# A change to a kernel

A Trainium2 kernel in raw Bass. Each change is traced through the code before it is run; then its result is given, and at the end why.

## The inputs

From the reference program:

~~~python
kernel_name = 'mk_metaformer_d1_conv_nchw128_r2_260359'
_drawn_inputs = setup_inputs
def setup_inputs(seed: int=0):
    np.random.seed(seed)
    _w = jnp.asarray
    def _rec_inputs():
        import jax
        import jax.numpy as jnp
        _gk = jax.random.key(seed)
        x = -0.0001636 + 1 * jax.random.normal(jax.random.fold_in(_gk, 1), (16, 64, 112, 112), jnp.float32)
        return x
    x = _rec_inputs()
    def _L0_conv_setup():
        import jax, jax.numpy as jnp
        import numpy as np
        key = jax.random.key(seed)
        k1, k2, k3 = jax.random.split(key, 3)
        B, C, H, W = (16, 64, 112, 112)
        x = jax.random.normal(k1, (B, C, H, W), dtype=jnp.float32)
        fan_in = 2 * 3 * 3
        bound = 1.0 / np.sqrt(fan_in)
        conv_w = jax.random.uniform(k2, (1, 2, 3, 3), jnp.float32, -bound, bound)
        conv_b = jax.random.uniform(k3, (1,), jnp.float32, -bound, bound)
        return {'x': x, 'conv_w': conv_w, 'conv_b': conv_b}
    _L0_conv_all = _L0_conv_setup()
    _L0_conv_in = {k: v for k, v in _L0_conv_all.items() if k in ('conv_w', 'conv_b')}
    del _L0_conv_all
    def _L0_ffn_setup():
        import jax, jax.numpy as jnp
        import numpy as np
        B, N, D, C, E, K = (8, 4096, 64, 64, 8, 2)
        key = jax.random.key(seed)
        k0, k1, k2 = jax.random.split(key, 3)
        x = jax.random.normal(k0, (B, N, D), dtype=jnp.float32)
        router_w = jax.random.normal(k1, (D, E), dtype=jnp.float32) * 0.05
        router_b = jnp.zeros((E,), dtype=jnp.float32)
        expert_w = jax.random.normal(k2, (E, D, C), dtype=jnp.float32) * (1.0 / np.sqrt(D))
        expert_b = jnp.zeros((E, C), dtype=jnp.float32)
        return {'x': x, 'router_w': router_w, 'router_b': router_b, 'expert_w': expert_w, 'expert_b': expert_b}
    _L0_ffn_all = _L0_ffn_setup()
    _L0_ffn_in = {k: v for k, v in _L0_ffn_all.items() if k in ('router_w', 'router_b', 'expert_w', 'expert_b')}
    del _L0_ffn_all
    return {'x': x, 'L0_conv_conv_w': _L0_conv_in['conv_w'], 'L0_conv_conv_b': _L0_conv_in['conv_b'], 'L0_ffn_router_w': _L0_ffn_in['router_w'], 'L0_ffn_router_b': _L0_ffn_in['router_b'], 'L0_ffn_expert_w': _L0_ffn_in['expert_w'], 'L0_ffn_expert_b': _L0_ffn_in['expert_b']}
def setup_inputs(seed=0):
    import zlib
    import numpy as np
    out = dict(_drawn_inputs(seed))
    spreads = {'L0_ffn_router_b': (0.0, 0.1), 'L0_ffn_expert_b': (0.0, 0.1)}
    factors = {}
    for name, (base, spread) in spreads.items():
        noise = np.random.default_rng([zlib.crc32(name.encode()), seed]).standard_normal(out[name].shape)
        drawn = base * np.exp(spread * noise) if base else spread * noise
        out[name] = jnp.asarray(drawn.astype(out[name].dtype))
    for name, factor in factors.items():
        out[name] = (out[name] * factor).astype(out[name].dtype)
    return out
~~~

## The kernel

This version passes the check below. Parts that the changes do not touch are left out, as marked.

~~~python
from contextlib import ExitStack
import numpy as np
import concourse.bass as bass
from concourse import mybir
F32 = mybir.dt.float32
BF16 = mybir.dt.bfloat16
F16 = mybir.dt.float16
ALU = mybir.AluOpType
ACT = mybir.ActivationFunctionType
AX = mybir.AxisListType
B, CH, H, W = 16, 64, 112, 112
E = 8
P = 128
PAIRS = B // 2
ROWS = 8
STEPS = H // ROWS
TOK = ROWS * W
HALF = TOK // 2
GRP = 4
NGRP = ROWS // GRP
KT = E // 2
UNITS = 2 * KT
LN = E + 2
T1N = CH + LN
CC = P + CH + 1
XA = 7
EARLY = 6
JOIN = 6
ACT_STEPS = 7
QUADS = 4
LAG = 2
QN = 2 * E + 2
SB = 64
G_LO = 5
QB, QA, QM = G_LO, 2 * E, 2 * E + 1
BLOCK, AGAIN = QB + E, QB
PN = 2 * BLOCK
SR = SB + 2 * PN
D_PAIR = (0, 1, 3, 0, 1, 3)
P_PAIR = 2
ND, NP = 6, 2
D_PLACE = (1, 2, 4, 5, 6, 8)
# ... lines 43 to 56 stand in the diff
    return e if e < G_LO else E + e
def part_col(col):
    return col if col < AGAIN else BLOCK + col - AGAIN
def constant_arrays():
    f = np.zeros((P, CC + 3 * W + E + P + 2), np.float32)
    for b in range(2):
        lo = b * CH
        f[lo:lo + CH, lo:lo + CH] = np.eye(CH) - 1.0 / CH
        f[lo:lo + CH, P:P + CH] = np.eye(CH) - 1.0 / CH
    f[:, P + CH] = 1.0 / CH
    o = CC
    for kw in range(3):
# ... lines 69 to 75 stand in the diff
    f[:, o + P] = 1.0
    for part in range(2):
        for b in range(2):
            row = b * SB + part * PN
            f[row + part_col(QM), o + b * CH:o + (b + 1) * CH] = -1.0
            low = slice(row + part_col(QB), row + part_col(QB) + E)
            f[low, o + P], f[low, o + P + 1] = -1.0, 1.0
    g = np.zeros((P, (KT + 2) * P), np.float32)
    for part in range(2):
        for b in range(2):
            row = b * SB + part * PN
            for k in range(KT):
                for e in range(2):
                    lo = k * P + e * CH
                    g[row + part_col(gate_col(2 * k + e)), lo:lo + CH] = 1.0
            g[row + part_col(QA), KT * P + b * CH:KT * P + (b + 1) * CH] = 1.0
    g[:, (KT + 1) * P:] = np.eye(P)
    return f, g
def gated_expert_program(nc, x, conv_w, conv_b, router_w, router_b, expert_w, expert_b, const_f, const_g, out):
    xv = x.rearrange("(q b) c h w -> q (b c) (h w)", b=2)
    ov = out.rearrange("(q b) c h w -> q (b c) (h w)", b=2)
    with ExitStack() as ctx:
# ... lines 98 to 103 left out
        cf = sb("cf", [P, CC + 3 * W + E + P + 2])
        cg = sb("cg", [P, (KT + 2) * P], F16)
# ... lines 106 to 108 left out
        centre_one = cf[:, P:P + CH]
        mean_col = cf[:, P + CH:CC]
        shift = [cf[0:W, CC + kw * W:CC + (kw + 1) * W] for kw in range(3)]
        prio_c = CC + 3 * W
        prio_in = cf[0:W, prio_c:prio_c + E]
        bias_c = prio_c + E
# ... lines 115 to 117 left out
        cg_load = gx_flat[:, 0:(KT + 2) * P]
        wst = gx_flat[:, (KT + 2) * P:(KT + 2) * P + KT * CH]
        ident = cg[0:W, (KT + 1) * P:(KT + 1) * P + W]
        rhs1 = sb("rhs1", [P, T1N])
        wr = sb("wr", [P, E])
        wc = sb("wc", [P, KT * CH])
# ... lines 124 to 127 left out
        prio = sb("prio", [W, E], BF16)
        brb = sb("brb", [W, E])
# ... lines 130 to 133 left out
        xct = sb("xct", [W, 2, 2 * ROWS, CH])
        sq = sb("sq", [W, 2 * ROWS, CH])
        early_l = sb("early_l", [W, EARLY * ROWS, 2, LN])
        early_s = sb("early_s", [W, 2, EARLY * ROWS * 2])
        logit_mean = sb("logit_mean", [W, H, 2, LN])
        stats = sb("stats", [W, 2, 2 * H])
        pooled = sb("pooled", [W, 2, 2, H + 2])
        r1 = sb("r1", [W, 2 * H])
        sig = sb("sig", [W, 2 * H])
        avm = sb("avm", [W, 2, 2 * H])
        av, am = avm[:, 0, :], avm[:, 1, :]
        e = sb("e", [W, 2 * H])
        p = sb("p", [W, 2 * H])
        u = sb("u", [W, 2 * H])
        gap = sb("gap", [W, 2 * H])
        rho = sb("rho", [W, 2 * H])
        top = sb("top", [W, 2 * H])
        top2 = sb("top2", [W, 2 * H])
        part_sum, r2, v2 = gap, gap, top2
        key_max = sb("key_max", [W, 2 * H], BF16)
        g1 = sb("g1", [W, 2 * H])
        g2 = sb("g2", [W, 2 * H])
        lg = sb("lg", [W, 2 * H, E])
        band_part = lg[:, :, :].rearrange("w n e -> w (n e)")[:, 0:W]
        dl = sb("dl", [W, 2 * H, E])
        key = sb("key", [W, 2 * H, E], BF16)
        oh1 = sb("oh1", [W, 2 * H, E], BF16)
        ge = sb("ge", [W, 2 * H, E], BF16)
        oh2 = sb("oh2", [W, 2 * H, E], BF16)
        q = sb("q", [W, H, 2 * QN])
# ... lines 164 to 171 left out
        gb = ps("gb", [P, 4, 512])
        moe = ps("moe", [P, 2, 512])
        tm = ps("tm", [P, 2, 512])
        conv_out = tm[0:W, 0, 0:2 * H]
        turn_out = tm[:, 1, :].bitcast(F16)
# ... lines 177 to 180 left out
        setup_dve = sem("setup_dve")
# ... lines 182 to 189 left out
        maxed = sem("maxed")
        summed = sem("summed")
        joined = sem("joined")
        b_act = sem("b_act")
        b_dve = sem("b_dve")
        b_pool = sem("b_pool")
        b_norm = sem("b_norm")
        pool_squared = sem("pool_squared")
        convolved = sem("convolved")
# ... lines 199 to 214 left out
        def at(r, first, per, n):
            return (r - first) * per + n
        def due(count):
            return count > 0
        def a_at(r, per_step, step, n):
            if r >= PAIRS:
                return PAIRS * STEPS * per_step
            return at(r, 0, per_step * STEPS, per_step * step + n)
        def b_at(r, per_round, n):
            return at(r, 1, per_round, n)
        def c_at(r, per_step, v, n):
            return at(r, 2, per_step * STEPS, per_step * v + n)
        def slot_at(r, v, add):
            return at(r, 2, add * STEPS // 2, add * (v // 2 + 1))
        def on(r, v):
            return 0 <= (r - 2) * STEPS + v < PAIRS * STEPS
        JOINS = 2
        b_sem = {B_DVE: b_dve, B_NORM: b_norm, B_POOL: b_pool, B_ACT: b_act}
# ... lines 233 to 238 left out
        def summed_at(r, step, g):
            if r == 0:
                return NGRP * step + g + 1
            return NGRP * STEPS + step + (step + 1) // 2 + 1 + (1 - step % 2 if g == 1 else 0)
        def b_done(eng, r, ops, name):
            if due(count := b_at(r, len(ops), ops.index(name) + 1)):
                eng.wait_ge(b_sem[ops], count)
        def centre_pairs(r):
            early = [moe, gb[:, 0:2, :], gb[:, 2:4, :], tm]
            return [tm] if r >= 2 else early[0:4 - r]
        def centre_pair(r, step, g):
            pairs = centre_pairs(r)
            pair = pairs[(NGRP * step + g) % len(pairs)]
            return pair[0:W, :, 0:GRP * T1N].rearrange("w b (j n) -> w b j n", j=GRP)
        def read_out(eng, r, step, g):
            if due(count := a_at(r, NGRP, step, g)):
                eng.wait_ge(centred_out, count)
        def logits_at(step):
            return (early_l, step * ROWS) if step < EARLY else (logit_mean, step * ROWS)
        def stats_at(step):
            n = step % STEPS
            return (early_s if n < EARLY else stats), 2 * ROWS * n
# ... lines 261 to 268 left out
        by_image = "w (h b) -> w b h"
        first, second = slice(0, H), slice(H, 2 * H)
        def wide(t, rows=slice(0, 2 * H)):
            return t[:, rows].unsqueeze(2).to_broadcast([W, rows.stop - rows.start, E])
        prios = prio[:, :].unsqueeze(1).to_broadcast([W, H, E])
        block = ctx.enter_context(nc.Block())
        @block.sync
        def _(sp):
            sp.dma_start(cf[:, :], const_f).then_inc(ld_first, 16)
            sp.dma_start(wr[0:CH, :], router_w).then_inc(ld_first, 16)
            sp.dma_start(wr[CH:P, :], router_w).then_inc(ld_first, 16)
# ... lines 280 to 282 left out
            def load_xd(r, pairs, v):
# ... lines 284 to 287 left out
                for b in range(2):
                    src = xv[bass.ds(pair, 1), b * CH:(b + 1) * CH, cols].rearrange("a p t -> p (a t)")
                    for half in range(2):
                        sp.dma_start(xd[half * CH:(half + 1) * CH, v % 2, b, :], src).then_inc(ld_xd[v % 2], 16)
# ... lines 292 to 303 left out
            def loads_a(r, pair, steps):
                for step in steps:
                    if due(count := a_at(r, NGRP, step - XA + 1, 0)):
# ... lines 307 to 323 left out
            for dst, src in (
                (cg_load, const_g),
                (wst.rearrange("p (k c) -> p k c", k=KT), expert_w.rearrange("(k e) d c -> (e d) k c", e=2)),
                (cwb[:, :], conv_w.rearrange("o c h w -> o (c h w)").to_broadcast([W, 18])),
                (cb[:, :], conv_b.rearrange("(o n) -> o n", o=1).to_broadcast([W, 1])),
                (brb[:, :], router_b.rearrange("(o n) -> o n", o=1).to_broadcast([W, E])),
# ... lines 330 to 332 left out
            for part in range(2):
                for b in range(2):
                    for first_row in (QB, part_col(QB)):
                        row = b * SB + part * PN + first_row
                        col = bias_c + b * CH
                        sp.dma_start(cf[row:row + E, col:col + CH], expert_b).then_inc(ld_bias, 16)
# ... lines 339 to 349 left out
        def _(pe):
            pe.wait_ge(ld_first, FIRST_LOADS)
            pe.matmul(gb[:, 1, 0:E], centre, wr[:, :], start=True, stop=True)
            pe.matmul(gb[:, 2, 0:1], centre, mean_col, start=True, stop=True).then_inc(setup_pe, 1)
            pe.wait_ge(setup_dve, 1)
            def centre_rows(r, step, g):
                if g == 0:
                    if due(count := at(r, 0, STEPS // XA * 16, (step // XA + 1) * 16)):
# ... lines 358 to 366 left out
                if step == 2 and g == 1 and r >= 2:
                    b_done(pe, r, B_ACT, "sig")
                pair = centre_pair(r, step, g)
                for j in range(GRP):
                    row = g * GRP + j
                    for b in range(2):
                        chans = slice(b * CH, (b + 1) * CH)
# ... lines 374 to 388 left out
            def spread(v, k, c, slot):
                for b in range(2):
                    rows = slice(b * SB, b * SB + 2 * PN)
                    last = pe.matmul(gb[:, 2 * slot + b, 0:HALF], cg[rows, k * P:(k + 1) * P],
                                     s[rows, v % 2, c * HALF:(c + 1) * HALF], start=True, stop=True)
                return last
            def spread_for_dve(r, v, i):
# ... lines 396 to 398 left out
                elif i == 3:
                    if due(count := c_at(r, NP, v, 2)):
                        pe.wait_ge(gate_out, count)
                else:
                    before = {1: 0, 2: 2, 4: 3, 5: 5}[i]
                    if due(count := c_at(r, ND, v, before)):
# ... lines 405 to 416 left out
            def spread_a1(r, step, v, A, Bp):
# ... lines 418 to 421 left out
                if Bp and step == 2:
                    b_done(pe, r, B_ACT, "sig")
                for c in range(2):
                    for b in range(2):
                        last = pe.matmul(tm[b * CH:(b + 1) * CH, c, 0:HALF],
                                         cg[0:SR, KT * P + b * CH:KT * P + (b + 1) * CH],
                                         s[0:SR, v % 2, c * HALF:(c + 1) * HALF], start=True, stop=True)
                last.then_inc(a1_spread, 1)
            def biases(r, v, c):
                if due(count := c_at(r, 2, v - 1, c + 1)):
                    pe.wait_ge(final, count)
                for b in range(2):
                    pe.matmul(moe[b * CH:(b + 1) * CH, c, 0:HALF], bw[:, b * CH:(b + 1) * CH],
                              s[0:SR, v % 2, c * HALF:(c + 1) * HALF],
                              start=True, stop=False, skip_group_check=True)
            def experts(u, k, c):
                for b in range(2):
                    last = pe.matmul(moe[b * CH:(b + 1) * CH, c, 0:HALF], wc[:, k * CH:(k + 1) * CH],
                                     gx[:, u, b, :], start=False, stop=(k == KT - 1), skip_group_check=True)
                last.then_inc(mixed, 1)
            def experts_of_dve(r, v, i):
                if due(count := c_at(r, ND, v, i + 1)):
                    pe.wait_ge(scaled_d, count)
                experts(i, D_PAIR[i], i // 3)
            def experts_of_pool(r, v, j):
                if due(count := c_at(r, NP, v, j + 1)):
# ... lines 448 to 454 stand in the diff
                    pe.wait_ge(a1_out, count)
                if due(count := c_at(r, 1, 3 - LAG, 1)):
                    pe.wait_ge(s_ready, count)
                for n in range(6):
                    ch, kh = n // 3, n % 3
                    last = pe.matmul(conv_out.rearrange("w (b h) -> w b h", b=2), band[:, n, :],
                                     pooled[:, ch, :, kh:kh + H], start=(n == 0), stop=(n == 5))
                last.then_inc(convolved, 1)
            def expert_weights():
                pe.wait_ge(ld_const, LOADS)
                read_out(pe, 1, 0, 0)
                pe.matmul(tm[:, 1, 0:KT * CH], centre, wst, start=True, stop=True).then_inc(setup_pe, 1)
            def early_body(r, Bp):
                for step in range(STEPS):
                    for g in range(NGRP):
                        centre_rows(r, step, g)
                    if Bp and step == 2:
                        pe.wait_ge(setup_pool, POOL_SETUP)
                        convolve(r, False)
                        expert_weights()
            def body(r, A, Bp, steps=STEPS):
                for step in range(steps):
# ... lines 477 to 500 left out
                    if Bp and step == 2:
# ... lines 502 to 504 left out
                    if ahead:
                        spread_a1(r, step, v + 1, A, Bp)
                    if cur:
                        biases(r, v, 1)
                        experts_of_dve(r, v, 3)
                    if cur:
                        spread_for_dve(r, v, 5)
                    if ahead:
                        spread_for_dve(r, v + 1, 0)
                    if A:
                        centre_rows(r, step, 1)
                    if cur:
                        experts_of_dve(r, v, 4)
                        experts_of_pool(r, v, 1)
            early_body(0, False)
            early_body(1, True)
            pe.wait_ge(setup_dve, 2)
            body(2, True, True)
            for r in range(3, PAIRS):
                body(r, True, True)
            body(PAIRS, False, True)
            body(PAIRS + 1, False, False)
            body(PAIRS + 2, False, False, LAG + 1)
        @block.vector
        def _(dve):
            dve.memset(ones[:, :], 1.0)
            dve.wait_ge(ld_first, FIRST_LOADS)
# ... lines 532 to 538 stand in the diff
                    dve.wait_ge(centred_out, count)
                to, lo = stats_at(step)
                if step == 0 and g == 0:
                    if due(count := at(r, 0, JOINS, 0)):
                        dve.wait_ge(joined, count)
                cols = slice(2 * GRP * g, 2 * GRP * (g + 1))
                dve.tensor_reduce(to[:, 0, lo + cols.start:lo + cols.stop], xct[:, step % 2, cols, :], AX.X, ALU.max) \
                   .then_inc(maxed, 1)
            def channel_sum(r, step, g):
                if r == 0 and step >= ACT_STEPS:
                    dve.wait_ge(pool_squared, NGRP * (step - ACT_STEPS) + g + 1)
                else:
                    dve.wait_ge(squared, squared_at(r, step, 2 * (g + 1)))
                to, lo = stats_at(step)
                cols = slice(2 * GRP * g, 2 * GRP * (g + 1))
                dve.tensor_reduce(to[:, 1, lo + cols.start:lo + cols.stop], sq[:, cols, :], AX.X, ALU.add) \
                   .then_inc(summed, 1)
            def scale_unit(r, v, i):
                c = i // 3
                if i == 0:
                    if due(count := slot_at(r, v, 64)):
                        dve.wait_ge(ld_xd[v % 2], count)
# ... lines 561 to 565 left out
                dve.tensor_tensor(gx[:, i, :, :], gb[:, 2 * slot:2 * slot + 2, 0:HALF],
                                  xd[:, v % 2, :, c * HALF:(c + 1) * HALF], ALU.mult).then_inc(scaled_d, 1)
            def finish(r, v, c):
# ... lines 569 to 577 left out
                dve.tensor_tensor(ot[:, sl, cols], moe[:, c, 0:HALF], tt[:, sl, cols], ALU.add).then_inc(final, 1)
            def own(r, name):
                b_done(dve, r, B_DVE, name)
            def largest(to, of, rows):
                return dve.tensor_reduce(to[:, rows], of[:, rows, :], AX.X, ALU.max)
            def at_top(of, t, rows):
                return dve.tensor_tensor(ge[:, rows, :], of[:, rows, :], wide(t, rows), ALU.is_ge)
            def largest_key(r, h, again, rows):
                own(r, f"ge{again}_{h}")
                dve.tensor_tensor(key[:, rows, :], ge[:, rows, :], prios, ALU.mult).then_inc(b_dve, 1)
                own(r, f"key{again}_{h}")
                largest(key_max, key, rows).then_inc(b_dve, 1)
            def first_expert(r, h):
                rows = (first, second)[h]
                b_done(dve, r, B_ACT, f"wide_{h}")
                dve.tensor_tensor(oh1[:, rows, :], prios, ge[:, rows, :], ALU.is_equal).then_inc(b_dve, 1)
                own(r, f"oh1_{h}")
                dve.scalar_tensor_tensor(out=dl[:, rows, :], in0=oh1[:, rows, :], scalar=-BIG, in1=lg[:, rows, :],
                                         op0=ALU.mult, op1=ALU.add).then_inc(b_dve, 1)
            def second_logit(r, h):
                rows = (first, second)[h]
                own(r, f"dl_{h}")
                largest(top2, dl, rows).then_inc(b_dve, 1)
                own(r, f"top2_{h}")
                dve.tensor_tensor(gap[:, rows], top2[:, rows], top[:, rows], ALU.subtract).then_inc(b_dve, 1)
            def second_expert(r, h):
                rows = (first, second)[h]
                b_done(dve, r, B_ACT, f"wide2_{h}")
                dve.tensor_tensor(oh2[:, rows, :], prios, ge[:, rows, :], ALU.is_equal).then_inc(b_dve, 1)
            def half_router(r, h, place):
                rows = (first, second)[h]
                if place == 0:
                    b_done(dve, r, B_POOL, f"bias_{h}")
                    largest(top, lg, rows).then_inc(b_dve, 1)
                elif place == 1:
                    own(r, f"top_{h}")
                    at_top(lg, top, rows).then_inc(b_dve, 1)
                elif place == 2:
                    largest_key(r, h, "", rows)
                elif place == 3:
                    first_expert(r, h)
                elif place == 4:
                    second_logit(r, h)
                elif place == 5:
                    own(r, f"top2_{h}")
                    at_top(dl, top2, rows).then_inc(b_dve, 1)
                elif place == 6:
# ... lines 625 to 665 stand in the diff
                dve.scalar_tensor_tensor(out=v2[:, :], in0=av, scalar=1.0, in1=part_sum[:, :],
                                         op0=ALU.add, op1=ALU.mult).then_inc(b_dve, 1)
            def scale(r):
                own(r, "r2")
                if due(count := b_at(r, len(B_POOL), 0)):
                    dve.wait_ge(b_pool, count)
                dve.scalar_tensor_tensor(out=rho[:, :], in0=av, scalar=1.0, in1=r2[:, :],
                                         op0=ALU.add, op1=ALU.mult).then_inc(b_dve, 1)
            def gate(r, step, late):
# ... lines 675 to 696 stand in the diff
                elif place >= 20:
                    half_router(r, 1, place - 20)
            def early_body(r, Bp):
                for step in range(STEPS):
                    channel_max(r, step, 0)
                    if step > 0 and (not Bp or step % 2 == 1):
                        channel_sum(r, step - 1, 1)
                    if step == 0 and Bp:
                        channel_sum(r - 1, STEPS - 1, 1)
                    if Bp:
# ... lines 707 to 713 stand in the diff
                        gate(r, step, True)
            def body(r, A, Bp, steps=STEPS):
                for step in range(steps):
                    v = step - LAG
                    cur, ahead = on(r, v), on(r, v + 1)
                    if Bp:
                        gate(r, step, False)
                    if cur:
                        scale_unit(r, v, 1)
                    if on(r, v - 1):
                        finish(r, v - 1, 1)
                    if cur:
                        scale_unit(r, v, 2)
                        scale_unit(r, v, 3)
                    if A:
                        channel_max(r, step, 0)
                    if Bp:
                        gate(r, step, True)
                    if cur:
                        scale_unit(r, v, 4)
                        finish(r, v, 0)
                    if cur:
# ... lines 736 to 749 left out
        def _(act):
            act.wait_ge(setup_dve, 1)
            def centred_to_sbuf(r, step, g):
                if g == 0:
                    if due(count := a_at(r, NGRP, step - 1, 0)):
                        act.wait_ge(maxed, count)
                    if due(count := squared_at(r, step - 1, 0)):
                        act.wait_ge(squared, count)
                    if r == 0 and step > ACT_STEPS + 1 or r == 1 and step < 2:
                        act.wait_ge(pool_squared, NGRP * (r * STEPS + step - 1 - ACT_STEPS))
                    if step == 0:
                        if due(count := at(r, 0, JOINS, 0)):
                            act.wait_ge(joined, count)
                    if step in (EARLY, STEPS // 2) and r > 0:
                        b_done(act, r, B_POOL, "lg_0" if step == EARLY else "lg_1")
                if due(count := a_at(r, NGRP, step, g + 1)):
                    act.wait_ge(centred, count)
                src = centre_pair(r, step, g)
                act.activation(xct[:, step % 2, 2 * GRP * g:2 * GRP * (g + 1), :]
                               .rearrange("w (j b) c -> w b j c", b=2), src[:, :, :, 0:CH], ACT.Copy)
                to, row = logits_at(step)
                row += g * GRP
                act.activation(to[:, row:row + GRP, :, :].rearrange("w j b n -> w b j n"), src[:, :, :, CH:T1N],
                               ACT.Copy).then_inc(centred_out, 1)
            def square(r, step, quad):
                if quad % 2 == 0:
                    if due(count := a_at(r, NGRP, step, quad // 2 + 1)):
# ... lines 777 to 782 left out
                to, lo = stats_at(step)
                for n in range(GRP * quad, GRP * (quad + 1)):
                    last = act.activation(sq[:, n, :], xct[:, step % 2, n, :], ACT.Square,
                                          accum_out=to[:, 1, lo + n:lo + n + 1])
                last.then_inc(squared, 1)
            def square_group(r, step, g):
                act.wait_ge(centred_out, a_at(r, NGRP, step, g + 1))
# ... lines 790 to 795 left out
            def part_one(r, v):
                if due(count := c_at(r, 1, v - 2, 1)):
                    act.wait_ge(turned, count)
                if v in (0, STEPS // 2):
                    h = 2 * v // STEPS
                    if due(count := b_at(r, len(B_POOL), B_POOL.index(f"qg_{h}") + 1 - len(B_POOL))):
                        act.wait_ge(b_pool, count)
                    if due(count := b_at(r, len(B_ACT), B_ACT.index(f"qa_{h}") + 1 - len(B_ACT))):
# ... lines 804 to 811 left out
            def gate_to_sbuf(r, v, j):
# ... lines 813 to 816 left out
                act.activation(gs[:, j, :, :], gb[:, 2:4, 0:HALF], ACT.Copy).then_inc(gate_out, 1)
            def a1_to_sbuf(r, v):
                if due(count := c_at(r, 1, v, 1)):
                    act.wait_ge(a1_spread, count)
                if due(count := c_at(r, 1, v - 2, 1)):
                    act.wait_ge(scaled_x, count)
                act.activation(a1s[:, v % 2, :].rearrange("p (c t) -> p c t", c=2), tm[:, :, 0:HALF], ACT.Identity,
                               bias=ones[:, :], scale=1.0).then_inc(a1_out, 1)
            def join_early(r):
                if r > 0:
                    b_done(act, r, B_POOL, "lg_0")
                if due(count := a_at(r, NGRP, EARLY, 0)):
                    act.wait_ge(maxed, count)
                    act.wait_ge(centred_out, count)
                if due(count := squared_at(r, EARLY, 0)):
                    act.wait_ge(squared, count)
                if r < 2:
                    act.wait_ge(summed, summed_at(r, EARLY - 1, 1))
                act.activation(stats[:, :, 0:EARLY * ROWS * 2], early_s[:, :, :], ACT.Copy).then_inc(joined, 1)
                act.activation(logit_mean[:, 0:EARLY * ROWS, :, :], early_l[:, :, :, :], ACT.Copy).then_inc(joined, 1)
            def gate_of_conv(r):
                if due(count := b_at(r, 1, 1)):
                    act.wait_ge(convolved, count)
                act.activation(sig[:, :].rearrange(by_image, b=2), conv_out.rearrange("w (b h) -> w b h", b=2),
                               ACT.Sigmoid, bias=cb[:, :], scale=1.0).then_inc(b_act, 1)
            def affine_to_q(r, h):
# ... lines 843 to 849 stand in the diff
                rows = (first, second)[h]
                b_done(act, r, B_DVE, f"key_max{again}_{h}")
                act.activation(ge[:, rows, :], wide(key_max, rows), ACT.Copy).then_inc(b_act, 1)
            def gates(r, h):
                rows = (first, second)[h]
                b_done(act, r, B_DVE, f"d_{h}")
                act.activation(g1[:, rows], gap[:, rows], ACT.Sigmoid, scale=-1.0).then_inc(b_act, 1)
                act.activation(g2[:, rows], gap[:, rows], ACT.Sigmoid, scale=1.0).then_inc(b_act, 1)
            def router(r, step):
                if step == 7:
                    widen(r, 0, "")
                elif step == 8:
                    gates(r, 0)
                elif step == 9:
                    widen(r, 0, "2")
                elif step == 11:
                    widen(r, 1, "")
                elif step == 12:
                    gates(r, 1)
                elif step == 13:
                    widen(r, 1, "2")
            def early_body(r, Bp):
                for step in range(STEPS):
                    centred_to_sbuf(r, step, 0)
                    if Bp or step < ACT_STEPS:
                        square_group(r, step, 0)
                    if Bp and step == 2:
                        gate_of_conv(r)
                    if Bp:
                        router(r, step)
                    centred_to_sbuf(r, step, 1)
                    if Bp and step % 2 == 0 or not Bp and step < ACT_STEPS:
                        square_group(r, step, 1)
                    elif Bp:
                        square(r, step, 2)
                        square(r, step, 3)
                    if Bp and step == 8:
# ... lines 887 to 889 left out
            def body(r, A, Bp, steps=STEPS, tail=True):
                for step in range(steps):
# ... lines 892 to 899 left out
                    if Bp:
# ... lines 901 to 910 left out
                    if Bp and step == 2:
# ... lines 912 to 916 left out
                    if Bp and step == 8:
# ... lines 918 to 935 left out
        def _(pool):
# ... lines 937 to 941 left out
            link(pool.memset(pooled[:, :, :, :], 0.0))
            link(pool.memset(parts[:, :, :, :], 0.0))
            link(pool.memset(powers[:, 0:1], CH * EPS1))
            link(pool.memset(powers[:, 1:2], CH * EPS2))
# ... lines 946 to 949 left out
            for n in range(6):
                for kw in range(3):
                    weight = cwb[:, 3 * n + kw:3 * n + kw + 1].to_broadcast([W, W])
                    link(pool.tensor_tensor(band[:, n, :] if kw == 0 else band_part, shift[kw], weight, ALU.mult))
                    if kw > 0:
                        link(pool.tensor_tensor(band[:, n, :], band[:, n, :], band_part, ALU.add))
# ... lines 956 to 958 left out
            link(pool.tensor_tensor(bias_base, bias_base, low_row.to_broadcast([SR, P]), ALU.mult))
            link(pool.tensor_tensor(bh[:, :], bh[:, :], high_sign.to_broadcast([SR, P]), ALU.mult))
            link(pool.tensor_tensor(bw[:, :], bias_base, bh[:, :], ALU.add))
            def square_group(step, g):
                pool.wait_ge(centred_out, a_at(0, NGRP, step, g + 1))
                pool.wait_ge(summed, summed_at(0, step - 1, g))
                cols = slice(2 * GRP * g, 2 * GRP * (g + 1))
                pool.tensor_tensor(sq[:, cols, :], xct[:, step % 2, cols, :], xct[:, step % 2, cols, :], ALU.mult) \
                    .then_inc(pool_squared, 1)
            def scale_unit(r, v, j):
# ... lines 969 to 975 left out
                pool.tensor_tensor(gx[:, ND + j, :, :], gs[:, j, :, :],
                                   xd[:, v % 2, :, j * HALF:(j + 1) * HALF], ALU.mult).then_inc(scaled_p, 1)
# ... lines 978 to 981 left out
            def scale_x(r, v):
# ... lines 983 to 989 left out
                pool.tensor_tensor(tt[:, sl, :], xc[:, sl, :], a1s[:, sl, :], ALU.mult).then_inc(scaled_x, 1)
            def own(r, name):
                b_done(pool, r, B_POOL, name)
            def logits_scaled(r, h):
                rows = (first, second)[h]
                if h == 0:
                    b_done(pool, r, B_DVE, "rho")
                    if due(count := b_at(r, len(B_POOL), 0)):
                        pool.wait_ge(b_pool, count)
                    if due(count := at(r, 0, JOINS, 0)):
                        pool.wait_ge(joined, count)
                pool.tensor_tensor(lg[:, rows, :].rearrange("w (h b) e -> w h b e", b=2),
                                   logit_mean[:, h * H // 2:(h + 1) * H // 2, :, 0:E],
                                   rho[:, rows].rearrange("w (h b) -> w h b", b=2).unsqueeze(3)
                                   .to_broadcast([W, H // 2, 2, E]), ALU.mult).then_inc(b_pool, 1)
            def logits_biased(r, h):
                rows = (first, second)[h]
                own(r, f"lg_{h}")
                pool.tensor_tensor(lg[:, rows, :], lg[:, rows, :],
                                   brb[:, :].unsqueeze(1).to_broadcast([W, H, E]), ALU.add).then_inc(b_pool, 1)
            def first_gates(r, h):
                rows = (first, second)[h]
                b_done(pool, r, B_DVE, f"dl_{h}")
                b_done(pool, r, B_ACT, f"g1_{h}")
                pool.tensor_tensor(lg[:, rows, :], oh1[:, rows, :], wide(g1, rows), ALU.mult).then_inc(b_pool, 1)
            def second_gates(r, h):
                rows = (first, second)[h]
                b_done(pool, r, B_DVE, f"oh2_{h}")
                b_done(pool, r, B_ACT, f"g2_{h}")
                pool.tensor_tensor(dl[:, rows, :], oh2[:, rows, :], wide(g2, rows), ALU.mult).then_inc(b_pool, 1)
            def summed_gates(r, h):
                rows = (first, second)[h]
                own(r, f"m2_{h}")
                if due(count := c_at(r, 1, (h + 1) * STEPS // 2, 0)):
                    pool.wait_ge(part1, count)
                    pool.wait_ge(rest1, count)
                pool.tensor_tensor(q_tokens[:, rows, QB:QB + E], lg[:, rows, :], dl[:, rows, :], ALU.add) \
                    .then_inc(b_pool, 1)
            def scaled_gates(r, h):
                rows = (first, second)[h]
                own(r, f"qb_{h}")
                rhos = wide(rho, rows)
                pool.tensor_tensor(q_tokens[:, rows, 0:G_LO], q_tokens[:, rows, QB:QB + G_LO], rhos[:, :, 0:G_LO],
                                   ALU.mult).then_inc(b_pool, 1)
                pool.tensor_tensor(q_tokens[:, rows, QB + E:QA], q_tokens[:, rows, QB + G_LO:QB + E],
                                   rhos[:, :, G_LO:E], ALU.mult).then_inc(b_pool, 1)
            def root_of(r, n, of):
                if n == 1:
                    pool.wait_ge(squared, squared_at(r, 0, 0))
                    if r <= 2:
                        pool.wait_ge(summed, summed_at(r - 1, STEPS - 1, 1))
                    if due(count := at(r, 0, JOINS, 0)):
                        pool.wait_ge(joined, count)
                    if due(count := b_at(r, len(B_DVE), 0)):
                        pool.wait_ge(b_dve, count)
                else:
# ... lines 1046 to 1055 stand in the diff
                    logits_biased(r, 0)
                elif step == 6:
                    logits_scaled(r, 1)
                elif step == 7:
                    logits_biased(r, 1)
                elif step == 9:
                    first_gates(r, 0)
                elif step == 10:
                    second_gates(r, 0)
                elif step == 11:
                    summed_gates(r, 0)
                elif step == 12:
                    scaled_gates(r, 0)
                elif step == 13:
                    first_gates(r, 1)
            def router_tail(r, step):
                if step == 0:
                    second_gates(r, 1)
                elif step == 1:
                    summed_gates(r, 1)
                elif step == 2:
                    scaled_gates(r, 1)
# ... lines 1078 to 1083 stand in the diff
                    cur, ahead, parting = on(r, v), on(r, v + 1), on(r, v + 2)
                    if cur:
                        scale_unit(r, v, 1)
                    if parting:
                        rest_one(r, v + 2)
                    if tail:
                        router_tail(r - 1, step)
                    if Bp:
                        router(r, step)
# ... lines 1093 to 1098 stand in the diff
            early_body(1)
            body(2, True)
            for r in range(3, PAIRS):
                body(r, True)
            body(PAIRS, True)
            body(PAIRS + 1, False)
            body(PAIRS + 2, False, LAG + 1, False)
_INS = ['x', 'L0_conv_conv_w', 'L0_conv_conv_b', 'L0_ffn_router_w', 'L0_ffn_router_b', 'L0_ffn_expert_w',
        'L0_ffn_expert_b']
_OUT = ((B, CH, H, W), 'float32')
def kernel(**inputs):
    import concourse.bacc as _bacc
    from concourse.bass_utils import run_bass_kernel_spmd as _run
    nc = _bacc.Bacc("TRN2", target_bir_lowering=False, num_devices=1)
    arrays, args = {}, []
    named = [(name, np.ascontiguousarray(inputs[name])) for name in _INS]
    named += list(zip(("const_f", "const_g"), constant_arrays()))
    for name, a in named:
        arrays[f"in_{name}_dram"] = a
        args.append(nc.dram_tensor(f"in_{name}_dram", a.shape, mybir.dt.from_np(a.dtype), kind="ExternalInput").ap())
    args.append(nc.dram_tensor("out_0_dram", _OUT[0], mybir.dt.from_np(np.dtype(_OUT[1])), kind="ExternalOutput").ap())
    gated_expert_program(nc, *args)
    r = _run(nc, [arrays], core_ids=[0])
    return r.results[0]["out_0_dram"]
~~~

## The check

Each version is built for the chip and then run in the instruction-level simulator with its race detector on. The run must end, and the outputs must be finite and agree with the reference within bounds. A version can fail by a data race, a semaphore race, a deadlock, NaN or inf, wrong values, a read of memory that it has not written, or a refusal by the build. The simulator fills memory that was never written with NaN and refuses most reads of bytes that still belong to an earlier tile.

## Change 1, to the kernel above

~~~diff
--- before.py
+++ after.py
@@ -43,14 +43,17 @@
 P_PLACE = (3, 7)
 EPS1, EPS2 = 1e-6, 1e-5
 BIG = 1e30
-ROOT = ("guess", "t_a", "u_a", "y_a", "t_b", "u_b", "y_b", "t_c", "u_c")
+ROOT = ("guess", "u_a", "t_a", "q_a", "y_a", "u_b", "w_b")
+ROOT_GAIN = 8.0 / 3.0
+SQRT_CH = 8.0
+R_UNIT = SQRT_CH / ROOT_GAIN
 HALF_ROUTER = ("top", "ge", "key", "key_max", "oh1", "dl", "top2", "d", "ge2", "key2", "key_max2", "oh2")
-B_DVE = (tuple(n + "1" for n in ROOT) + ("r1", "pool_max", "pool_mean", "av", "am", "part_sum", "v2")
+B_DVE = (tuple(n + "1" for n in ROOT) + ("r1", "av", "part_sum", "v2")
          + tuple(n + "2" for n in ROOT) + ("r2", "rho") + tuple(n + "_0" for n in HALF_ROUTER)
          + tuple(n + "_1" for n in HALF_ROUTER))
 B_POOL = ("lg_0", "bias_0", "lg_1", "bias_1", "m1_0", "m2_0", "qb_0", "ql_0", "qg_0", "m1_1", "m2_1", "qb_1",
           "ql_1", "qg_1")
-B_NORM = ("e1", "e2")
+B_NORM = ("e1", "pool_max", "pool_mean", "am", "e2")
 B_ACT = ("sig", "wide_0", "g1_0", "g2_0", "qa_0", "wide2_0", "wide_1", "g1_1", "g2_1", "wide2_1", "qa_1")
 GUESS = 0x5F3759DF
 def gate_col(e):
@@ -69,7 +72,7 @@
         for w_out in range(W):
             w_in = w_out + kw - 1
             if 0 <= w_in < W:
-                f[w_in, o + kw * W + w_out] = 8.0
+                f[w_in, o + kw * W + w_out] = R_UNIT
     o += 3 * W
     f[:, o:o + E] = np.arange(E, 0, -1)
     o += E
@@ -448,7 +451,7 @@
                     pe.wait_ge(scaled_p, count)
                 experts(ND + j, P_PAIR, j)
             def convolve(r, A):
-                b_done(pe, r, B_DVE, "pool_mean")
+                b_done(pe, r, B_NORM, "pool_mean")
                 if A:
                     read_out(pe, r, 2, 1)
                 if due(count := c_at(r, 1, 2 - LAG, 1)):
@@ -532,7 +535,7 @@
             dve.tensor_copy(rhs1[:, 0:CH], centre_one)
             dve.tensor_copy(rhs1[:, CH + E:T1N - 1], mean_col)
             dve.wait_ge(setup_pe, 1)
-            dve.tensor_scalar(rhs1[:, CH:CH + E], gb[:, 1, 0:E], 8.0, None, ALU.mult)
+            dve.tensor_scalar(rhs1[:, CH:CH + E], gb[:, 1, 0:E], R_UNIT, None, ALU.mult)
             dve.tensor_copy(rhs1[:, T1N - 1:T1N], gb[:, 2, 0:1]).then_inc(setup_dve, 1)
             def channel_max(r, step, g):
                 if due(count := a_at(r, NGRP, step, g + 1)):
@@ -625,41 +628,34 @@
                     largest_key(r, h, "2", rows)
                 else:
                     second_expert(r, h)
-            def by_h(t):
-                return t.rearrange("w (h b) -> w h b", b=2)
             def root_guess(r, n):
                 b_done(dve, r, B_NORM, f"e{n}")
                 dve.tensor_scalar(p_int, e_int, -0.5, float(GUESS), ALU.mult, ALU.add).then_inc(b_dve, 1)
-            def root_step(r, n, it, to):
-                before = f"y_{'abc'[it - 1]}{n}" if it else f"guess{n}"
+            def square_times_e(r, n, before, tag, scalar):
                 own(r, before)
                 dve.tensor_tensor(u[:, :], p[:, :], p[:, :], ALU.mult).then_inc(b_dve, 1)
-                own(r, f"t_{'abc'[it]}{n}")
-                dve.scalar_tensor_tensor(out=u[:, :], in0=u[:, :], scalar=-0.5, in1=e[:, :],
+                own(r, f"u_{tag}{n}")
+                dve.scalar_tensor_tensor(out=u[:, :], in0=u[:, :], scalar=scalar, in1=e[:, :],
                                          op0=ALU.mult, op1=ALU.mult).then_inc(b_dve, 1)
-                own(r, f"u_{'abc'[it]}{n}")
+            def third_order(r, n):
+                own(r, f"t_a{n}")
+                dve.scalar_tensor_tensor(out=u[:, :], in0=u[:, :], scalar=-10.0 / 3.0, in1=u[:, :],
+                                         op0=ALU.add, op1=ALU.mult).then_inc(b_dve, 1)
+                own(r, f"q_a{n}")
+                dve.scalar_tensor_tensor(out=p[:, :], in0=u[:, :], scalar=5.0, in1=p[:, :],
+                                         op0=ALU.add, op1=ALU.mult).then_inc(b_dve, 1)
+            def second_order(r, n, to):
+                square_times_e(r, n, f"y_a{n}", "b", -0.5 / ROOT_GAIN ** 2)
+                own(r, f"w_b{n}")
                 dve.scalar_tensor_tensor(out=to[:, :], in0=u[:, :], scalar=1.5, in1=p[:, :],
                                          op0=ALU.add, op1=ALU.mult).then_inc(b_dve, 1)
-            def to_pool(r):
-                own(r, "r1")
-                if due(count := a_at(r, NGRP, 0, 0)):
-                    dve.wait_ge(maxed, count)
-                if due(count := at(r, 0, JOINS, 0)):
-                    dve.wait_ge(joined, count)
-                if due(count := b_at(r, 1, 0)):
-                    dve.wait_ge(convolved, count)
-                dve.tensor_tensor(pooled[:, 0, :, 1:H + 1], stats[:, 0, :].rearrange(by_image, b=2),
-                                  r1[:, :].rearrange(by_image, b=2), ALU.mult).then_inc(b_dve, 1)
-                dve.tensor_tensor(pooled[:, 1, :, 1:H + 1], logit_mean[:, :, :, E + 1].rearrange("w h b -> w b h"),
-                                  r1[:, :].rearrange(by_image, b=2), ALU.mult).then_inc(b_dve, 1)
             def affine(r):
                 b_done(dve, r, B_ACT, "sig")
                 if due(count := b_at(r, len(B_ACT), 0)):
                     dve.wait_ge(b_act, count)
-                dve.scalar_tensor_tensor(out=av, in0=sig[:, :], scalar=8.0, in1=r1[:, :],
+                dve.scalar_tensor_tensor(out=av, in0=sig[:, :], scalar=R_UNIT, in1=r1[:, :],
                                          op0=ALU.mult, op1=ALU.mult).then_inc(b_dve, 1)
                 own(r, "av")
-                dve.tensor_tensor(by_h(am), by_h(av), logit_mean[:, :, :, E], ALU.mult).then_inc(b_dve, 1)
                 dve.scalar_tensor_tensor(out=part_sum[:, :], in0=av, scalar=1.0, in1=stats[:, 1, :],
                                          op0=ALU.add, op1=ALU.mult).then_inc(b_dve, 1)
                 own(r, "part_sum")
@@ -675,22 +671,20 @@
                 place = 2 * step + late
                 if place == 1:
                     root_guess(r, 1)
-                    root_step(r, 1, 0, p)
+                    square_times_e(r, 1, "guess1", "a", 1.0)
                 elif place == 2:
-                    root_step(r, 1, 1, p)
+                    third_order(r, 1)
                 elif place == 3:
-                    root_step(r, 1, 2, r1)
-                elif place == 4:
-                    to_pool(r)
+                    second_order(r, 1, r1)
                 elif place == 6:
                     affine(r)
                 elif place == 7:
                     root_guess(r, 2)
-                    root_step(r, 2, 0, p)
+                    square_times_e(r, 2, "guess2", "a", 1.0)
                 elif place == 8:
-                    root_step(r, 2, 1, p)
+                    third_order(r, 2)
                 elif place == 9:
-                    root_step(r, 2, 2, r2)
+                    second_order(r, 2, r2)
                     scale(r)
                 elif 12 <= place < 20:
                     half_router(r, 0, place - 12)
@@ -707,7 +701,7 @@
                         gate(r, step, False)
                     if Bp and step == 4:
                         dve.wait_ge(setup_pe, 2)
-                        dve.tensor_scalar(wc[:, :], tm[:, 1, 0:KT * CH], 8.0, None, ALU.mult).then_inc(setup_dve, 1)
+                        dve.tensor_scalar(wc[:, :], tm[:, 1, 0:KT * CH], R_UNIT, None, ALU.mult).then_inc(setup_dve, 1)
                     channel_max(r, step, 1)
                     channel_sum(r, step, 0)
                     if Bp:
@@ -843,7 +837,7 @@
                 rows = (first, second)[h]
                 if due(count := c_at(r, 1, (h + 1) * STEPS // 2, 0)):
                     act.wait_ge(rest1, count)
-                b_done(act, r, B_DVE, "am")
+                b_done(act, r, B_NORM, "am")
                 act.activation(q_tokens[:, rows, QA:QA + 2], avm[:, :, rows].rearrange("w k n -> w n k"), ACT.Copy) \
                    .then_inc(b_act, 1)
             def widen(r, h, again):
@@ -1046,10 +1040,27 @@
                     b_done(pool, r, B_DVE, "v2")
                 pool.tensor_tensor(e[:, :], of, powers[:, n - 1:n].to_broadcast([W, 2 * H]), ALU.add) \
                     .then_inc(b_norm, 1)
+            def to_pool(r):
+                b_done(pool, r, B_DVE, "r1")
+                if due(count := a_at(r, NGRP, 0, 0)):
+                    pool.wait_ge(maxed, count)
+                if due(count := at(r, 0, JOINS, 0)):
+                    pool.wait_ge(joined, count)
+                if due(count := b_at(r, 1, 0)):
+                    pool.wait_ge(convolved, count)
+                pool.tensor_tensor(pooled[:, 0, :, 1:H + 1], stats[:, 0, :].rearrange(by_image, b=2),
+                                   r1[:, :].rearrange(by_image, b=2), ALU.mult).then_inc(b_norm, 1)
+                pool.tensor_tensor(pooled[:, 1, :, 1:H + 1], logit_mean[:, :, :, E + 1].rearrange("w h b -> w b h"),
+                                   r1[:, :].rearrange(by_image, b=2), ALU.mult).then_inc(b_norm, 1)
+            def affine_of_mean(r):
+                b_done(pool, r, B_DVE, "av")
+                pool.tensor_tensor(am.rearrange("w (h b) -> w h b", b=2), av.rearrange("w (h b) -> w h b", b=2),
+                                   logit_mean[:, :, :, E], ALU.mult).then_inc(b_norm, 1)
             def router(r, step):
                 if step == 0:
                     root_of(r, 1, stats[:, 1, :])
                 elif step == 3:
+                    affine_of_mean(r)
                     root_of(r, 2, v2[:, :])
                 elif step == 5:
                     logits_scaled(r, 0)
@@ -1078,6 +1089,8 @@
             def early_body(r):
                 for step in range(STEPS):
                     router(r, step)
+                    if step == 1:
+                        to_pool(r)
             def body(r, Bp, steps=STEPS, tail=True):
                 for step in range(steps):
                     v = step - LAG
@@ -1093,6 +1106,8 @@
                     if ahead:
                         scale_unit(r, v + 1, 0)
                         scale_x(r, v + 1)
+                    if Bp and step == 1:
+                        to_pool(r)
             for step in range(ACT_STEPS, STEPS):
                 for g in range(NGRP):
                     square_group(step, g)
~~~

### Trace

1. Hunks in order.
- Constants: `ROOT` becomes seven names. `ROOT_GAIN`, `SQRT_CH` and `R_UNIT` are new. `B_DVE` loses `pool_max`, `pool_mean` and `am`; `B_NORM` gains them.
- `constant_arrays`, `rhs1`, `wc`: the factor 8.0 becomes `R_UNIT`.
- PE `convolve`: the wait moves to `b_norm`.
- DVE: new root helpers; `to_pool` and the `am` product are removed; `gate` is rescheduled.
- ACT `affine_to_q`: waits for `am` on `b_norm`.
- Pool: gains `to_pool` (step 1, early and normal bodies) and `affine_of_mean` (step 3). These touch `pooled`, `stats`, `logit_mean`, `r1` and `avm`.

2. Arithmetic of the root. With t = e·p², `t_a` stores t, `q_a` stores (t − 10/3)·t, and `y_a` stores (t² − 10t/3 + 5)·p. The third-order step is p(15 − 10t + 3t²)/8, so the stored value is 8/3 of it, which is `ROOT_GAIN`. In `second_order`, the scalar −0.5/`ROOT_GAIN`² gives `w_b` = −t/2 for the true t, and the last operation gives 8/3 of a Newton step. A guess off by 3.4% has t off by about 0.07; the cubic step leaves about 1e-4 and the Newton step about 1e-8, which is fp32 level.

3. Is the gain undone everywhere? `R_UNIT` = 8/(8/3) = 3, and e holds 64 times the variance plus 64·eps. Thus 3·r1 = 3·(8/3)/(8σ) = 1/σ.
- `av` takes `R_UNIT`·sig·r1.
- The conv input `pooled` carries r1, and `band` carries `R_UNIT` from `shift`.
- Logits take `rho`, which holds r2, against `rhs1` with `R_UNIT`.
- Scaled gates take `rho` against `wc` with `R_UNIT`.
- Biases use unscaled gates.
- `part_sum` uses only `av` and the sums.
The printed consumers are consistent.

4. Do the DVE increments match the names? Place 1 gives guess1, u_a1, t_a1 (counts 1 to 3). Place 2 gives q_a1, y_a1 (4, 5). Place 3 gives u_b1, w_b1, r1 (6 to 8). Place 6 gives av, part_sum, v2 (9 to 11). Places 7 to 9 give counts 12 to 18 and then r2 (19), followed by rho (20). Then come 24 half-router names, total 44. Each dependent operation has `own` on its predecessor, or waits on another engine that itself waited for it (as `av` does for r1 through `sig`): `square_times_e` waits for `before` and `u_{tag}`, `third_order` for t_a and q_a, `second_order` for w_b. The DRAIN warning on same-engine read-after-write in the Trainium skill's VectorE page is therefore met.

5. Does `b_norm` match? Pool issues e1 at step 0, two in `to_pool` at step 1, then am and e2 at step 3: counts 1 to 5, in `B_NORM` order. Round 2 runs 6 to 10, and round 8 (`PAIRS`) ends at 40. The increments of round r all come from Pool. `root_guess` n=1 waits for 5(r−1)+1, n=2 for 5(r−1)+5, PE for +3 and ACT for +4.

6. Inputs of the moved `to_pool`. r1: `b_done(pool, r, B_DVE, "r1")`. `stats[:, 0]`: `maxed` at 28r covers the last maximum of round r−1, and `joined` at 2r covers the early rows. Late `logit_mean` rows are written by ACT with `centred_out`; each `channel_max` waited for it before incrementing `maxed`, so the order carries over. `pooled` being overwritten: `convolved` ≥ r−1. The initial memset of `pooled` is early in Pool's own `link` chain, and PE also waits for `setup_pool`. How `link` waits is left out, but Pool's wait for r1 itself follows e1, which Pool issues after the memset.

7. Can later writers overtake the Pool reads?
- ACT writes `logit_mean` from step 6 after `lg_0`, and `join_early` waits for it too. Pool's `lg_0` waits for rho, rho follows guess2, and guess2 waited for e2, count 5 of the round, which covers pool_max, pool_mean and am.
- DVE `channel_max` at step 6 overwrites `stats[:, 0, 96:]`. DVE passed guess2 at place 7 (step 3), so pool_max has finished.
- r1 of round r+1 follows that round's e1 (count 5r+1), hence after pool_mean of round r.
- `av` of round r+1 likewise comes after the am read.
All four close.

8. `am` as a new cross-engine write: ACT's qa_0 and qa_1 of the previous round read `avm`. DVE waits for the full `b_act` of that round before writing `av`, and Pool waits for `av` before writing `am`, so the reads are done. ACT then waits for `am`, which itself follows `av`, so both halves of `avm` are ready.

9. Waits lost on DVE. `to_pool` held `maxed`, `joined` and `convolved`. `part_sum` still reads `stats[:, 1]`; DVE's e1 wait inherits Pool's `squared`, `summed` (where taken) and `joined` waits from `root_of`. The `sig` wait covers `convolved`. Nothing else used those waits.

10. Deadlock? Pool at the end of step 1 waits for r1, issued by DVE at place 3, mid step 1. Before it DVE needs `channel_max(r, 1, 0)` (up to round 7), `scale_unit` 1 to 3 and `finish(v−1, 1)`. The latter needs `scaled_p` for unit j=1 of v−1, which Pool issued in step 0. The gate copies for v need `gs` freed by v−1, again step 0. PE reaches `convolve` only in step 2, and ACT reaches `gate_of_conv` in step 2, so neither blocks DVE's step 1. At step 3 Pool waits for av and then v2, both in `affine` at place 6, which depends on sig from step 2. In round 1 `early_body(1)` runs after Pool's squaring loop, which feeds `channel_sum`. In round 8 `body(PAIRS, True)` on Pool pairs with PE's `body(PAIRS, False, True)`, and `a_at` is capped at 224, which DVE reached. No cycle appears.

11. Legality. The new Pool operands `pooled`, `stats`, `logit_mean`, `r1` and `avm` are all SBUF fp32, so the Trainium skill's rule that GpSimd cannot touch PSUM is kept. `by_image` is in the outer scope. The removed `by_h` has no remaining printed use. No buffer grows.

12. Forecast: no fault found. The riskiest access is Pool's read of `stats[:, 0]` and `logit_mean` against the step 6 overwrites, closed by `b_done(dve, r, B_NORM, f"e{n}")` with n=2, through rho to `lg_0`. The remaining risk is an old name or factor in lines left out.

Verdict before the run: it passes the check (chance of passing: 90 in 100).

### Result

The version passed the check. It also gave the right result on a Trainium2 chip.

## Why change 1 passed

A near version failed with a data race:

~~~text
RaceCondition: Single-core race (core 0)
READ(avm) without proper synchronization with prior op WRITE(avm) which is DVE instruction #82, but this READ is only synchronized with DVE instructions through #76.
Prior Instruction I-12771 : DVE TensorScalarPtr wait:S[b_act]>=1 out=[dt.float32@avm_set:[[448, 112], [1, 224]]] in=[dt.float32@sig_set:[[224, 112], [1, 224]], 3, dt.float32@r1_set:[[224, 112], [1, 224]]] op0=AluOpType.mult reverse0=False op1=AluOpType.mult reverse1=False apply_transpose=False is_tensor_scalar_addr=False is_scalar_tensor_tensor=True is_tensor_tensor_scan=False negate_second_output=False  update:S[b_dve]++1
[cut]
~~~

From that version to this one:

~~~diff
--- before.py
+++ after.py
@@ -656,4 +656,5 @@
                 dve.scalar_tensor_tensor(out=av, in0=sig[:, :], scalar=R_UNIT, in1=r1[:, :],
                                          op0=ALU.mult, op1=ALU.mult).then_inc(b_dve, 1)
+                own(r, "av")
                 dve.scalar_tensor_tensor(out=part_sum[:, :], in0=av, scalar=1.0, in1=stats[:, 1, :],
                                          op0=ALU.add, op1=ALU.mult).then_inc(b_dve, 1)
~~~

The easiest break is in `affine`. DVE writes `av`, a half of `avm`, and the very next DVE operation, `part_sum`, reads it as `in0=av`. Change 1 removes the `am` product that stood between them, so `own(r, "av")` now directly guards `part_sum`. That line waits on `b_dve` for the count of `av` (9 in round 1). `own(r, "part_sum")` does the same for `v2`.

The near version drops only `own(r, "av")`. Its message names the write I-12771, which is the `av` operation: inputs `sig` and `r1`, scalar 3, update `b_dve`. It says the read of `avm` is synchronized with DVE only through #76, while the write is #82. The reader is cut from the message; it is likely `part_sum`, the operation behind the deleted wait. Pool's `b_done(pool, r, B_DVE, "av")` and ACT's wait for `am` are unchanged by that edit.

The deciding rule is that issue order on DVE does not make a read see the preceding write. It comes from the message and from the Trainium skill's VectorE page, which says the DRAIN does not make a same-engine read-after-write safe.

The moved Pool work holds as well: it waits for `r1` and `av`, and e2's count of 5 on `b_norm` precedes the step 6 overwrites.

The trace in hindsight. The forecast was right. Step 4 decided the point that the near run tests: "Each dependent operation has `own` on its predecessor". It listed the root waits but never quoted `own(r, "av")`, so that guard was covered only by the general claim. Steps 5 to 8 closed the new Pool accesses.

The recount agrees: 44 names in `B_DVE`, 5 in `B_NORM`, 40 at round 8, a cap of 224, and columns from 96.

Step 6 rested on the left-out `link` waits, and step 10 on left-out parts of the PE and ACT bodies. The result settles the closing doubt about an old name or factor in left-out lines for the tested inputs.

To carry over. When an operation between a producer and a consumer on VectorE moves to another engine, check that the consumer still has a completion wait on the producer, because a wait that looks made for the moved operation may be the only guard of the one that stays.
